# Stage-1 layernorm normalisation moved from VectorE to GpSimd, with a two-slot RSTD

A Trainium2 kernel in raw Bass, reviewed for correctness before it was run.

## The reference

~~~python
import numpy as np
import jax
import jax.numpy as jnp
def _softmax(x, axis=-1):
    return jax.nn.softmax(x, axis=axis)
def _gelu(x):
    return jax.nn.gelu(x, approximate=True)
def _silu(x):
    return jax.nn.silu(x)
def _sigmoid(x):
    return jax.nn.sigmoid(x)
def _layernorm(x, axis=-1, eps=1e-05):
    m = jnp.mean(x, axis=axis, keepdims=True)
    v = jnp.var(x, axis=axis, keepdims=True)
    return (x - m) / jnp.sqrt(v + eps)
def _scatter_add(tgt, idx, src, axis=0):
    return tgt.at[idx].add(src)
def _segment_sum(src, seg, n):
    return jax.ops.segment_sum(src, seg, n)
kernel_name = 'mk_xattn_ffn_d1_seqx_r8_43a415'
def setup_inputs(seed: int=0):
    np.random.seed(seed)
    _w = jnp.asarray
    def _rec_inputs():
        import jax
        import jax.numpy as jnp
        _rk = jax.random.key(seed)
        x = -0.0002928 + 1 * jax.random.normal(jax.random.fold_in(_rk, 1), (128, 64, 128), jnp.float32)
        _lenS = 64 - jax.random.randint(jax.random.fold_in(_rk, 7), (128,), 0, max(1, 64 // 4) + 1, jnp.int32)
        _lenS2 = 64 - jax.random.randint(jax.random.fold_in(_rk, 8), (128,), 0, max(1, 64 // 4) + 1, jnp.int32)
        _ctx_1024P = jax.random.normal(jax.random.fold_in(_rk, 11), (128, 16, 128), jnp.float32)
        _ctx_1024c = jax.random.dirichlet(jax.random.fold_in(_rk, 511), 0.3 * jnp.ones((16,), jnp.float32), (128, 64))
        _ctx_1024t = jnp.einsum('bsk,bkd->bsd', _ctx_1024c, _ctx_1024P)
        _ctx_1024t = _ctx_1024t * jax.lax.rsqrt(jnp.mean(jnp.square(_ctx_1024t)) + 1e-12) * 0.953939
        ctx_1024 = -1.39393e-06 + 0.999914 * (_ctx_1024t + 0.3 * jax.random.normal(jax.random.fold_in(_rk, 611), (128, 64, 128), jnp.float32))
        return (x, ctx_1024)
    x, ctx_1024 = _rec_inputs()
    def _L0_xattn_setup():
        import jax, jax.numpy as jnp
        import numpy as np
        D_MODEL = 128
        NUM_HEADS = 16
        D_K = D_MODEL // NUM_HEADS
        def _split_heads(x, B, S):
            return x.reshape(B, S, NUM_HEADS, D_K).transpose(0, 2, 1, 3)
        key = jax.random.key(seed)
        ks = jax.random.split(key, 12)
        B, S, D = (2, 256, D_MODEL)
        s = 1.0 / np.sqrt(D)
        inp = {'Q': jax.random.normal(ks[0], (B, S, D), jnp.float32), 'K': jax.random.normal(ks[1], (B, S, D), jnp.float32), 'V': jax.random.normal(ks[2], (B, S, D), jnp.float32), 'Wq': jax.random.normal(ks[3], (D, D), jnp.float32) * s, 'bq': jax.random.normal(ks[4], (D,), jnp.float32) * s, 'Wk': jax.random.normal(ks[5], (D, D), jnp.float32) * s, 'bk': jax.random.normal(ks[6], (D,), jnp.float32) * s, 'Wv': jax.random.normal(ks[7], (D, D), jnp.float32) * s, 'bv': jax.random.normal(ks[8], (D,), jnp.float32) * s, 'Wo': jax.random.normal(ks[9], (D, D), jnp.float32) * s, 'bo': jax.random.normal(ks[10], (D,), jnp.float32) * s}
        return inp
    _L0_xattn_all = _L0_xattn_setup()
    _L0_xattn_in = {k: v for k, v in _L0_xattn_all.items() if k in ('Wq', 'bq', 'Wk', 'bk', 'Wv', 'bv', 'Wo', 'bo')}
    del _L0_xattn_all
    def _L0_ffn_setup():
        import jax, jax.numpy as jnp
        import numpy as np
        D_MODEL, D_FF, N_EXP = (128, 512, 8)
        key = jax.random.key(seed)
        ks = jax.random.split(key, 8)
        s = lambda fan_in: 1.0 / np.sqrt(fan_in)
        x = jax.random.normal(ks[0], (4, 256, D_MODEL), dtype=jnp.float32)
        Wr = jax.random.uniform(ks[1], (N_EXP, D_MODEL), jnp.float32, -s(D_MODEL), s(D_MODEL))
        br = jax.random.uniform(ks[2], (N_EXP,), jnp.float32, -s(D_MODEL), s(D_MODEL))
        W1 = jax.random.uniform(ks[3], (N_EXP, D_FF, D_MODEL), jnp.float32, -s(D_MODEL), s(D_MODEL))
        b1 = jax.random.uniform(ks[4], (N_EXP, D_FF), jnp.float32, -s(D_MODEL), s(D_MODEL))
        W2 = jax.random.uniform(ks[5], (N_EXP, D_MODEL, D_FF), jnp.float32, -s(D_FF), s(D_FF))
        b2 = jax.random.uniform(ks[6], (N_EXP, D_MODEL), jnp.float32, -s(D_FF), s(D_FF))
        return {'x': x, 'Wr': Wr, 'br': br, 'W1': W1, 'b1': b1, 'W2': W2, 'b2': b2}
    _L0_ffn_all = _L0_ffn_setup()
    _L0_ffn_in = {k: v for k, v in _L0_ffn_all.items() if k in ('Wr', 'br', 'W1', 'b1', 'W2', 'b2')}
    del _L0_ffn_all
    return {'x': x, 'ctx_1024': ctx_1024, 'L0_xattn_Wq': _L0_xattn_in['Wq'], 'L0_xattn_bq': _L0_xattn_in['bq'], 'L0_xattn_Wk': _L0_xattn_in['Wk'], 'L0_xattn_bk': _L0_xattn_in['bk'], 'L0_xattn_Wv': _L0_xattn_in['Wv'], 'L0_xattn_bv': _L0_xattn_in['bv'], 'L0_xattn_Wo': _L0_xattn_in['Wo'], 'L0_xattn_bo': _L0_xattn_in['bo'], 'L0_ffn_Wr': _L0_ffn_in['Wr'], 'L0_ffn_br': _L0_ffn_in['br'], 'L0_ffn_W1': _L0_ffn_in['W1'], 'L0_ffn_b1': _L0_ffn_in['b1'], 'L0_ffn_W2': _L0_ffn_in['W2'], 'L0_ffn_b2': _L0_ffn_in['b2']}
def reference(x, ctx_1024, L0_xattn_Wq, L0_xattn_bq, L0_xattn_Wk, L0_xattn_bk, L0_xattn_Wv, L0_xattn_bv, L0_xattn_Wo, L0_xattn_bo, L0_ffn_Wr, L0_ffn_br, L0_ffn_W1, L0_ffn_b1, L0_ffn_W2, L0_ffn_b2):
    import jax
    import jax.numpy as jnp
    def _L0_xattn_ref(Q, K, V, Wq, bq, Wk, bk, Wv, bv, Wo, bo):
        import jax, jax.numpy as jnp
        import numpy as np
        D_MODEL = 128
        NUM_HEADS = 16
        D_K = D_MODEL // NUM_HEADS
        def _split_heads(x, B, S):
            return x.reshape(B, S, NUM_HEADS, D_K).transpose(0, 2, 1, 3)
        B, S, D = Q.shape
        q = _split_heads(Q @ Wq.T + bq, B, S)
        k = _split_heads(K @ Wk.T + bk, B, S)
        v = _split_heads(V @ Wv.T + bv, B, S)
        scale = 1.0 / np.sqrt(D_K).astype(np.float32)
        scores = jnp.einsum('bhqd,bhkd->bhqk', q, k) * scale
        probs = jax.nn.softmax(scores, axis=-1)
        out = jnp.einsum('bhqk,bhkd->bhqd', probs, v)
        out = out.transpose(0, 2, 1, 3).reshape(B, S, D)
        return out @ Wo.T + bo
    def _L0_ffn_ref(x, Wr, br, W1, b1, W2, b2):
        import jax, jax.numpy as jnp
        import numpy as np
        D_MODEL, D_FF, N_EXP = (128, 512, 8)
        B, S, D = x.shape
        xf = x.reshape(-1, D)
        logits = xf @ Wr.T + br
        expert_idx = jnp.argmax(logits, axis=-1)
        h = jax.nn.relu(jnp.einsum('td,efd->etf', xf, W1) + b1[:, None, :])
        y = jnp.einsum('etf,edf->etd', h, W2) + b2[:, None, :]
        out = y[expert_idx, jnp.arange(xf.shape[0])]
        return out.reshape(B, S, D)
    x = x + _L0_xattn_ref(_layernorm(x, axis=-1), ctx_1024, ctx_1024, L0_xattn_Wq, L0_xattn_bq, L0_xattn_Wk, L0_xattn_bk, L0_xattn_Wv, L0_xattn_bv, L0_xattn_Wo, L0_xattn_bo)
    x = x + _L0_ffn_ref(_layernorm(x, axis=-1), L0_ffn_Wr, L0_ffn_br, L0_ffn_W1, L0_ffn_b1, L0_ffn_W2, L0_ffn_b2)
    return x
_drawn_inputs = setup_inputs
def setup_inputs(seed=0):
    import zlib
    import numpy as np
    out = dict(_drawn_inputs(seed))
    spreads = {}
    factors = {'L0_xattn_bk': 8.0, 'L0_ffn_b1': 3.258}
    for name, (base, spread) in spreads.items():
        noise = np.random.default_rng([zlib.crc32(name.encode()), seed]).standard_normal(out[name].shape)
        drawn = base * np.exp(spread * noise) if base else spread * noise
        out[name] = jnp.asarray(drawn.astype(out[name].dtype))
    for name, factor in factors.items():
        out[name] = (out[name] * factor).astype(out[name].dtype)
    return out
~~~

## The kernel before

This version passed the check below.

Parts that the change does not touch are left out, as marked.

~~~python
import concourse.bass as bass
from concourse import mybir
from contextlib import ExitStack
import numpy as np
P = 128
D = 128
SEQ = 64
BATCH = 128
TOK = BATCH * SEQ
NT = TOK // P
GT = 4
NG = NT // GT
GW = GT * P
H = 16
DK = D // H
HP = H // 2
E = 8
F = 512
FC = F // P
CAP = TOK + P
NB = TOK // P + E - 1
PADS = NB - TOK // P
ROWS = E * CAP + PADS * P
ST = 8
NS = NT // ST
RR = 8
ID, MU, RS = D, D + 1, D + 2
RW = D + 4
WEW = F + FC + D
EPS = 1e-5
SCALE = float(1.0 / np.sqrt(np.float32(DK)))
C_ID, C_TRI, C_ONE, C_OWN, C_DEN, C_SEL, C_PREF, C_BASE, C_LIM, C_BLK, C_EPS, C_1H, C_END = np.cumsum(
    [0, P, P, P, 2 * DK, GT * 64, GT * P, E, E, NT, NB, 1, ST]).tolist()
(W_Q, W_K, W_V, W_BQ, W_BK, W_O, W_BV, W_BO, W_R, W_BR, W_END) = np.cumsum(
    [0, D, D, D, 1, 1, D, P, D, E, E]).tolist()
def constants():
# ... lines 37 to 41 left out
    for r in range(2):
        half = slice(SEQ * r, SEQ * r + SEQ)
        c[half, C_OWN + DK * r:C_OWN + DK * (r + 1)] = 1
        for t in range(GT):
            for z in range(2):
                c[half, C_DEN + 64 * t + 32 * z + 16 * z + DK * r + t:C_DEN + 64 * t + 32 * z + 16 * z + DK * (r + 1):GT] = 1
    for t in range(GT):
        c[:, C_SEL + P * t:C_SEL + P * (t + 1)] = (p[:, None] // DK == p[None, :] // DK) & (p[:, None] % DK == t)
    c[:, C_PREF:C_PREF + E] = E - np.arange(E)
# ... lines 51 to 57 left out
    ids = np.ascontiguousarray(np.arange(TOK, dtype=np.int32).reshape(NT, P).T)
    return c, pad, ids
L_RD = 6
L_MUL = 7
L_X1 = 8
M_BN = L_X1 + 1
M_MOM = M_BN + ST - 1
M_SEED = 17
M_INV = (18, 19)
M_TR = L_X1 + 2
M_LG = M_TR + 1
M_TOP = 20
M_HOT = 21
M_RANK = 21
M_POS = 22
M_OUT = 22
INV_STEPS = 12
RK = 2 * P + 2 * ST * E
STEPS = NT - ST + M_OUT + ST // 2
class Step:
# ... lines 78 to 80 left out
    def back(self, k):
        q, r = divmod(self.r - k, self.ring)
        return Step(self.it + q if q else self.it, r, self.ring)
    def turn(self, k):
        return self.it * (self.ring // k) + self.r // k + 1
    def batch(self, m):
        if self.r != m % ST:
            return None
        j = self.it - m // ST if m >= ST else self.it
        return None if isinstance(j, int) and not 0 <= j < NS else j
def need(eng, sem, value):
    if not isinstance(value, int) or value > 0:
        eng.wait_ge(sem, value)
def steps(eng, first, last, ring, body, peel=0, tail=0):
    lo = -(-max(first, peel) // ring)
    hi = (last - tail) // ring
    for n in range(first, lo * ring):
# ... lines 98 to 105 left out
        body(Step(n // ring, n % ring, ring))
def each_step(body):
    for n in range(STEPS):
        body(Step(n // ST, n % ST, ST))
def build(nc, x, ctxT, wts, we, w2, con, pad, ids, out):
    f32, i32 = mybir.dt.float32, mybir.dt.int32
    ALU, ACT, AX = mybir.AluOpType, mybir.ActivationFunctionType, mybir.AxisListType
    x_v = x.rearrange("(t p) d -> p t d", p=P)
    rows = nc.dram_tensor("rows", (ROWS, RW), f32).ap()
    ctx = ExitStack()
    with ctx:
        def sb(name, *shape, dt=f32):
            return ctx.enter_context(nc.sbuf_tensor(name, list(shape), dt))
        def sem(name):
            return ctx.enter_context(nc.semaphore(name))
        def sems(name, n):
            return [sem(f"{name}{i}") for i in range(n)]
        X = sb("X", P, NT, RW)
        BIG = sb("BIG", P, 3 * TOK)
        QT = BIG[:, 0:TOK]
        KT = BIG[:, TOK:2 * TOK]
        V = BIG[:, 2 * TOK:3 * TOK]
        C = sb("C", P, C_END)
        ident = C[:, C_ID:C_ID + P]
        W = sb("W", P, W_END)
        WQ, WK, WV, WO, BV = (W[:, a:a + D] for a in (W_Q, W_K, W_V, W_O, W_BV))
        BO = W[:, W_BO:W_BO + D]
        BQK = W[:, W_BQ:W_BQ + 2]
        WR, BR = W[:, W_R:W_R + E], W[:, W_BR:W_BR + E]
        X1T = sb("X1T", P, 4, 2, P)
        STAT2, MS2 = sb("STAT2", P, ST, 6), sb("MS2", P, 4, ST)
        VAR2 = sb("VAR2", P, ST)
        HALF, Y, YY = sb("HALF", P, ST), sb("Y", P, ST), sb("YY", P, ST)
        LG, PREF = sb("LG", P, ST, E), sb("PREF", P, ST, E)
        TOP = sb("TOP", P, ST)
        HOT = sb("HOT", P, ST + 1, E, dt=mybir.dt.bfloat16)
        COUNT = sb("COUNT", P, 2, P, dt=mybir.dt.bfloat16)
        BASE = sb("BASE", P, E)
        POS = sb("POS", P, ST + 1, E)
        DEST = sb("DEST", P, ST)
        STAT, MS = sb("STAT", P, GT, 6), sb("MS", P, 4, GT)
        MV = sb("MV", P, 2, 2, GT)
        SD, RSTD = sb("SD", P, 2, GT), sb("RSTD", P, GT)
        KM = sb("KM", P, 2, HP, GW)
        SB = sb("SB", P, 2, H * SEQ)
        MX = sb("MX", P, 2, H)
        PT = sb("PT", P, 2, HP, P)
        XN = SB[:].rearrange("p r (t d) -> p (r t) d", d=D)[:, 0:2 * GT, :].rearrange("p (r t) d -> p r t d", r=2)
        XNT = SB[:, 1, :].rearrange("p (r w) -> p r w", r=2)
        CT = PT[:].rearrange("p r (k a) d -> p (r k) (a d)", k=2)
        VP = sb("VP", P, 2, 2, HP, 32)
        NUM = sb("NUM", P, 8, P)
        RD = sb("RD", P, 2, P)
        OT = sb("OT", P, 2, P)
        def big(at, *shape):
            n = int(np.prod(shape))
            v = BIG[:, at:at + n]
            if len(shape) == 2:
                v = v.rearrange("p (a b) -> p a b", a=shape[0])
            if len(shape) == 3:
                v = v.rearrange("p (a b c) -> p a b c", a=shape[0], b=shape[1])
            return v, at + n
        at = 0
        PADR, at = big(at, RW)
        CMP, at = big(at, NB * E)
        TE, at = big(at, 6, E)
        TB, at = big(at, 4, NB)
        TABI, at = big(at, 2, NB)
        TABI = TABI[0:1].bitcast(i32)
        WE, at = big(at, E, WEW)
        RT, at = big(at, RR, RW)
        RN, at = big(at, 4, P)
        XT, at = big(at, 2, P)
        km = KM[:].rearrange("p r h k -> p (r h k)")
        W2 = km[:, 0:E * F].rearrange("p (e c d) -> p e c d", e=E, c=FC)
        WS = km[:, E * F:E * F + 4 * WEW].rearrange("p (r f) -> p r f", r=4)
        HT = SB[:, 0, :].rearrange("p (r f) -> p r f", r=2)
        YO = SB[:, 1, :].rearrange("p (r d) -> p r d", r=RR)
        assert at <= 3 * TOK
        IDS = sb("IDS", P, NT, dt=i32)
        DESTI = sb("DESTI", P, ST, dt=i32)
        CNTI = sb("CNTI", 1, E, dt=i32)
        PS = ctx.enter_context(nc.psum_tensor("PS", [P, 8 * 512], f32))
        def bank(k, n=1):
            return PS[:, 512 * k:512 * (k + n)]
        con_in, w_in, ids_in, w2_in = sem("con_in"), sem("w_in"), sem("ids_in"), sem("w2_in")
        x_in, ct_in = sems("x_in", 4), sems("ct_in", 4)
        stat_done, mv_done, sd_done, rstd_done, xn_done = (sem(n) for n in ("stat_done", "mv_done", "sd_done", "rstd_done", "xn_done"))
        xt_done, xnt_ready = sem("xt_done"), sem("xnt_ready")
        q_done, k_done, v_done = sem("q_done"), sem("k_done"), sem("v_done")
        q_kept, k_kept, v_kept = sem("q_kept"), sem("k_kept"), sem("v_kept")
        bo_mm, bo_ready, xb_done = sem("bo_mm"), sem("bo_ready"), sem("xb_done")
        zeroed = sem("zeroed")
        km_in = sems("km_in", 2)
# ... lines 200 to 213 left out
        base_carry = sem("base_carry")
        routed, sent = sems("routed", 4), sem("sent")
        padr_in, pads_out = sem("padr_in"), sem("pads_out")
        cnt_ready, tab_step, tab_ready = sem("cnt_ready"), sem("tab_step"), sem("tab_ready")
# ... lines 218 to 223 left out
        def _(sp):
            def load_group(s):
                def go(before):
                    if before:
                        sp.wait_ge(stat_done, s.n - 3)
                    sp.dma_start(X[:, bass.ds(s.n * GT, GT), 0:D], x_v[:, bass.ds(s.n * GT, GT), :]).then_inc(x_in[s.r], 16)
                    if isinstance(s.n, int) and s.n == 0:
                        sp.dma_start(C[:], con).then_inc(con_in, 16)
                        sp.dma_start(W[:], wts).then_inc(w_in, 16)
                        sp.dma_start(IDS[:], ids).then_inc(ids_in, 16)
                    if before:
                        sp.wait_ge(v_done, s.n - 3)
                        sp.wait_ge(k_done, s.n - 3)
                    sp.dma_start(CT[:, s.r, :], ctxT[:, bass.ds(s.n * GW, GW)]).then_inc(ct_in[s.r], 16)
                go(not isinstance(s.n, int) or s.n >= 4)
            steps(sp, 0, NG, 4, load_group, peel=4)
            sp.wait_ge(zeroed, 2)
            def spread(s):
                sp.wait_ge(q_kept, s.n + 1)
                sp.sem_inc(spread_go, 1)
                need(sp, s_done, GT * (s.n - 1))
                sp.sem_inc(spread_go, 1)
                at = bass.ds(s.n * GW, GW)
                for g in range(2):
                    for j in range(HP):
                        own = slice(SEQ * g + DK * j, SEQ * g + DK * (j + 1))
                        sp.dma_start(KM[own, s.r, j, :], KT[own, at]).then_inc(km_in[s.r], 16)
            steps(sp, 0, NG, 2, spread, peel=2)
            sp.wait_ge(s_done, NT)
            sp.dma_start(W2, w2).then_inc(w2_in, 16)
            sp.wait_ge(vp_done, NT)
            for r in range(2):
                sp.wait_ge(km_in[r], 16 * H * (NG // 2))
            sp.dma_start(PADR[:], pad).then_inc(padr_in, 16)
            sp.dma_start(WE[:], we).then_inc(we_in, 16)
            sp.wait_ge(padr_in, 16)
            for k in range(PADS):
                sp.dma_start(rows[E * CAP + k * P:E * CAP + (k + 1) * P, :], PADR[:]).then_inc(pads_out, 16)
            sp.wait_ge(cnt_ready, 1)
            for e in range(E):
                end = sp.value_load(CNTI[0:1, e:e + 1], min_val=0, max_val=ROWS - P)
                sp.dma_start(rows[bass.ds(end, P), :], PADR[:]).then_inc(pads_out, 16)
            sp.wait_ge(tab_ready, 1)
            sp.wait_ge(pads_out, 16 * (PADS + E))
            def load_block(s):
                whole = not isinstance(s.n, int)
                if whole or s.n < NB:
                    row = sp.value_load(TABI[0:1, 0, bass.ds(s.n, 1)], min_val=0, max_val=ROWS - P)
                    if isinstance(s.n, int) and s.n == 0:
                        for q in range(4):
                            sp.wait_ge(routed[q], 16 * NT // 4)
                    need(sp, y_out[s.r], 16 * s.it)
                    sp.dma_start(RT[:, s.r, :], rows[bass.ds(row, P), :]).then_inc(rt_in[s.r], 16)
            steps(sp, 0, NB, RR, load_block, peel=RR)
        @block.gpsimd
        def _(pool):
            nc.gpsimd.memset(KM[:], 0.0).then_inc(zeroed, 1)
            nc.gpsimd.memset(VP[:], 0.0).then_inc(zeroed, 1)
            pool.wait_ge(ids_in, 16)
            nc.gpsimd.tensor_copy(X[:, :, ID:ID + 1].bitcast(i32), IDS[:].unsqueeze(2)).then_inc(id_done, 1)
            nc.gpsimd.memset(X[:, :, RS + 1:RW], 0.0).then_inc(id_done, 1)
            pool.wait_ge(bo_ready, 1)
            def add_bias(s):
                pool.wait_ge(xn_done, s.n + 1)
                g = X[:, bass.ds(s.n * GT, GT), 0:D]
                nc.gpsimd.tensor_tensor(g, g, BO.unsqueeze(1).to_broadcast([P, GT, D]), ALU.add).then_inc(xb_done, 1)
            steps(pool, 0, NG, 2, add_bias)
            pool.wait_ge(v_kept, NG)
            pool.wait_ge(zeroed, 2)
            pool.wait_ge(id_done, 2)
            last_row, last_token = pool.to_reg(ROWS - 1), pool.to_reg(TOK - 1)
            def newton(j, first, last):
                for k in range(first, last):
                    turn, part = divmod(k, 4)
                    if part == 0:
                        op = nc.gpsimd.tensor_tensor(YY[:], Y[:], Y[:], ALU.mult)
                    elif part == 1:
                        op = nc.gpsimd.tensor_tensor(YY[:], YY[:], HALF[:], ALU.mult)
                    elif part == 2:
                        op = nc.gpsimd.tensor_tensor(YY[:], C[:, C_1H:C_1H + ST], YY[:], ALU.subtract)
                    else:
                        end = Y[:] if turn < INV_STEPS // 4 - 1 else X[:, bass.ds(j * ST, ST), RS]
                        op = nc.gpsimd.tensor_tensor(end, YY[:], Y[:], ALU.mult)
                    op.then_inc(inv_step, 1)
                    pool.wait_ge(inv_step, INV_STEPS * j + k + 1)
            def masks(s):
                if s.n < NT:
                    t = s
                    need(pool, od_done, t.n - 1)
                    for z in range(2):
                        dst = VP[:, t.r % 2].rearrange("p b (c z) m -> p (b c) z m", z=2)[:, :, z, 16 * z:16 * z + 16].rearrange("p g (r w) -> p g r w", w=DK)
                        v = V[:, bass.ds(t.n * P, P)].rearrange("p (g z w) -> p g z w", z=2, w=DK)[:, :, z, :].unsqueeze(2).to_broadcast([P, 8, 2, DK])
                        own = C[:, C_OWN:C_OWN + 2 * DK].rearrange("p (r w) -> p r w", w=DK).unsqueeze(1).to_broadcast([P, 8, 2, DK])
                        last = nc.gpsimd.tensor_tensor(dst, v, own, ALU.mult)
                    last.then_inc(vp_done, 1)
                j = s.batch(M_OUT)
                if j is not None:
                    pool.wait_ge(dest_done, j + 1)
                    for q in range(4):
                        need(pool, routed[q], 16 * (ST // 4) * j)
                    pool.sem_inc(sent, 1)
                    nc.gpsimd.tensor_copy(DESTI[:], DEST[:]).then_inc(desti_done, 1)
                    pool.wait_ge(desti_done, j + 1)
                    pool.sem_inc(sent, 1)
                j = s.batch(M_INV[0])
                if j is not None:
                    pool.wait_ge(seed_step, 4 * j + 4)
                    newton(j, 0, 6)
                j = s.batch(M_INV[1])
                if j is not None:
                    newton(j, 6, INV_STEPS)
                for t in range(ST):
                    j = s.batch(M_OUT + t // 2)
                    if j is not None:
                        pool.sem_inc(sent, 1)
                        nc.gpsimd.indirect_dma_start(
                            out=rows, out_offset=bass.IndirectOffsetOnAxis(ap=DESTI[:, t:t + 1], axis=0),
                            in_=X[:, j * ST + t, :], in_offset=None,
                            bounds_check=last_row, oob_is_err=False).then_inc(routed[t % 4], 16)
            each_step(masks)
            def home(s):
                pool.wait_ge(yo_ready, s.n + 1)
                pool.sem_inc(sent, 1)
                nc.gpsimd.indirect_dma_start(
                    out=out, out_offset=bass.IndirectOffsetOnAxis(ap=RT[:, s.r, ID:ID + 1].bitcast(i32), axis=0),
                    in_=YO[:, s.r, :], in_offset=None, bounds_check=last_token, oob_is_err=False).then_inc(y_out[s.r], 16)
            steps(pool, 0, NB, RR, home)
            for r in range(RR):
                pool.wait_ge(y_out[r], 16 * len(range(r, NB, RR)))
        @block.scalar
        def _(act):
            act.wait_ge(con_in, 16)
            def root(n, dst, src, slots, mv, sd, rstd):
                need(act, rstd, n + 1 - slots)
                act.wait_ge(mv, n + 1)
                nc.scalar.activation(dst, src, ACT.Sqrt, bias=C[:, C_EPS:C_EPS + 1]).then_inc(sd, 1)
            def keep(t):
                whole = not isinstance(t.n, int)
                if whole or t.n < NG:
                    root(t.n, SD[:, t.r, :], MV[:, t.r, 1, :], 2, mv_done, sd_done, rstd_done)
                if not whole and t.n < 1:
                    return
                s = t.back(1)
                act.wait_ge(xt_done, s.n + 1)
                need(act, q_done, s.n - 1)
                nc.scalar.copy(XNT[:, s.r, :], bank(s.r)).then_inc(xnt_ready, 1)
                if isinstance(s.n, int) and s.n == 0:
                    act.wait_ge(w_in, 16)
                act.wait_ge(k_done, s.n + 1)
                nc.scalar.activation(KT[:, bass.ds(s.n * GW, GW)], bank(4 + s.r), ACT.Identity, bias=BQK[:, 1:2]).then_inc(k_kept, 1)
                act.wait_ge(v_done, s.n + 1)
                nc.scalar.copy(V[:, bass.ds(s.n * GW, GW)], bank(6 + s.r)).then_inc(v_kept, 1)
                act.wait_ge(q_done, s.n + 1)
                nc.scalar.activation(QT[:, bass.ds(s.n * GW, GW)], bank(2 + s.r), ACT.Identity, bias=BQK[:, 0:1]).then_inc(q_kept, 1)
            steps(act, 0, NG + 1, 2, keep, peel=4, tail=1)
            def softmax(s):
                n = s.n
# ... lines 381 to 392 left out
                        nc.scalar.copy(X1T[:, i].rearrange("p t d -> p (t d)"), bank(6)[:, 2 * P:4 * P]).then_inc(x1t_ready, 1)
                if 1 <= n < NT + 1:
                    act.wait_ge(pt_done, 2 * (n - 1) + 2)
                    nc.scalar.copy(PT[:, (n - 1) % 2, 4:8, :].rearrange("p a b -> p (a b)"), bank(4)).then_inc(pt_ready, 1)
                if n < NT:
                    act.wait_ge(sub_done, n + 1)
                    nc.scalar.activation(SB[:, n % 2, :], SB[:, n % 2, :], ACT.Exp, scale=SCALE).then_inc(exp_done, 1)
            each_step(softmax)
            act.wait_ge(we_in, 16)
            act.wait_ge(tab_ready, 1)
            def ffn(s):
                whole = not isinstance(s.n, int)
                if whole or 1 <= s.n < NB + 1:
                    b = s.back(1)
                    act.wait_ge(bx_done, b.n + 1)
                    need(act, h_done, b.n - 1)
                    nc.scalar.copy(XT[:, b.r % 2, :], bank(b.r % 2)[:, 0:P]).then_inc(bxt_ready, 1)
                if whole or s.n < NB:
                    need(act, h_done, s.n - 3)
                    need(act, yx_done, s.n - 3)
                    ex = act.value_load(TABI[0:1, 1, bass.ds(s.n, 1)], min_val=0, max_val=E - 1)
                    nc.scalar.copy(WS[:, s.r % 4, :], WE[:, bass.ds(ex, 1), :].rearrange("p e f -> p (e f)")).then_inc(ws_ready, 1)
                if whole or s.n >= 2:
                    b = s.back(2)
                    act.wait_ge(hb_done, b.n + 1)
                    nc.scalar.activation(HT[:, b.r % 2, :], HT[:, b.r % 2, :], ACT.Relu).then_inc(h_ready, 1)
            steps(act, 0, NB + 2, RR, ffn, peel=RR, tail=2)
        @block.vector
        def _(dve):
            def moments(n, st, ms, mean, var, half, gap, mv, var_read):
                m0, m1, v0, v1 = (st[:, :, k] for k in (1, 4, 2, 5))
                need(dve, mv, n)
                nc.vector.tensor_tensor(ms[:, 0, :], m0, m1, ALU.add)
                nc.vector.tensor_tensor(ms[:, 1, :], v0, v1, ALU.add)
                nc.vector.tensor_tensor(ms[:, 2, :], m0, m1, ALU.subtract).then_inc(half, 1)
                dve.wait_ge(half, n + 1)
                need(dve, *var_read)
                nc.vector.tensor_scalar(mean, ms[:, 0, :], 0.5, None, ALU.mult)
                nc.vector.scalar_tensor_tensor(ms[:, 3, :], ms[:, 2, :], 0.25, ms[:, 2, :], ALU.mult, ALU.mult).then_inc(gap, 1)
                dve.wait_ge(gap, n + 1)
                nc.vector.scalar_tensor_tensor(var, ms[:, 1, :], 1.0 / D, ms[:, 3, :], ALU.mult, ALU.add).then_inc(mv, 1)
            def inverse(n, inv, root, sd, rstd, done):
                need(dve, done, n)
                dve.wait_ge(sd, n + 1)
                nc.vector.reciprocal(inv, root).then_inc(rstd, 1)
                dve.wait_ge(rstd, n + 1)
            def normalise(dst, src, mean, inv):
                return nc.vector.tensor_scalar(dst, src, mean, inv, ALU.subtract, ALU.mult)
            def stage1(s):
                whole = not isinstance(s.n, int)
                if whole or s.n < NG:
                    dve.wait_ge(x_in[s.r], 16 * (s.it + 1))
                    xg = X[:, bass.ds(s.n * GT, GT), 0:D]
                    need(dve, half_done, s.n)
                    for t in range(GT):
                        last = nc.vector.bn_stats(STAT[:, t, :], xg[:, t, :])
                    last.then_inc(stat_done, 1)
                    dve.wait_ge(stat_done, s.n + 1)
                    need(dve, xn_done, s.n - 1)
                    moments(s.n, STAT, MS, MV[:, s.r % 2, 0, :], MV[:, s.r % 2, 1, :], half_done, gap_done, mv_done, (sd_done, s.n - 1))
                if whole or 1 <= s.n < NG + 1:
                    b = s.back(1)
                    need(dve, xt_done, b.n - 1)
                    xb = X[:, bass.ds(b.n * GT, GT), 0:D]
                    inverse(b.n, RSTD[:], SD[:, b.r % 2, :], sd_done, rstd_done, xn_done)
                    for t in range(GT):
                        last = normalise(XN[:, b.r % 2, t, :], xb[:, t, :], MV[:, b.r % 2, 0, t:t + 1], RSTD[:, t:t + 1])
                    last.then_inc(xn_done, 1)
                if not whole and s.n == 1:
                    dve.wait_ge(w_in, 16)
                    dve.wait_ge(bo_mm, 1)
                    nc.vector.tensor_tensor(BO, bank(7)[:, 0:D], BO, ALU.add).then_inc(bo_ready, 1)
                    dve.wait_ge(wr_mm, 1)
                    nc.vector.scalar_tensor_tensor(WR, bank(7)[:, D:D + E], -1.0 / D, WR, ALU.mult, ALU.add).then_inc(wr_ready, 1)
            steps(dve, 0, NG + 1, 4, stage1, peel=4, tail=1)
            nc.vector.memset(HOT[:, ST, :], 0.0).then_inc(zero_row, 1)
            nc.vector.tensor_copy(COUNT[:].rearrange("p a b -> p (a b)"), C[:, C_TRI:C_TRI + 2 * P]).then_inc(zero_row, 1)
            nc.vector.tensor_copy(BASE[:], C[:, C_BASE:C_BASE + E]).then_inc(base_carry, 1)
            def stage3_early(s):
                j = s.batch(M_TOP)
                if j is not None:
                    need(dve, dest_done, j)
                    need(dve, hot_done, j)
                    dve.wait_ge(lgp_done, 4 * j + 4)
                    dve.wait_ge(inv_step, INV_STEPS * (j + 1))
                    nc.vector.tensor_tensor(PREF[:], bank(7)[:, 2 * P + ST * E * (j % 2):2 * P + ST * E * (j % 2 + 1)].rearrange("p (t e) -> p t e", e=E),
                                            X[:, bass.ds(j * ST, ST), RS:RS + 1].to_broadcast([P, ST, E]), ALU.mult).then_inc(scaled, 1)
                    dve.wait_ge(scaled, j + 1)
                    nc.vector.tensor_tensor(LG[:], PREF[:], BR.unsqueeze(1).to_broadcast([P, ST, E]), ALU.add).then_inc(lg_ready, 1)
                    dve.wait_ge(lg_ready, j + 1)
                    nc.vector.tensor_reduce(TOP[:], LG[:], axis=AX.X, op=ALU.max).then_inc(top_done, 1)
                    dve.wait_ge(top_done, j + 1)
                    nc.vector.tensor_tensor(PREF[:], LG[:], TOP[:].unsqueeze(2).to_broadcast([P, ST, E]), ALU.is_ge).then_inc(eq_done, 1)
                j = s.batch(M_HOT)
                if j is not None:
                    dve.wait_ge(eq_done, j + 1)
                    nc.vector.tensor_tensor(LG[:], PREF[:], C[:, C_PREF:C_PREF + E].unsqueeze(1).to_broadcast([P, ST, E]), ALU.mult).then_inc(pref_done, 1)
                    dve.wait_ge(pref_done, j + 1)
                    nc.vector.tensor_reduce(TOP[:], LG[:], axis=AX.X, op=ALU.max).then_inc(best_done, 1)
                    dve.wait_ge(best_done, j + 1)
                    need(dve, rank_done, j)
                    need(dve, posm_done, j)
                    nc.vector.tensor_tensor(HOT[:, 0:ST, :], LG[:], TOP[:].unsqueeze(2).to_broadcast([P, ST, E]), ALU.is_ge).then_inc(hot_done, 1)
                j = s.batch(M_POS)
                if j is not None:
                    dve.wait_ge(rank_done, j + 1)
                    dve.wait_ge(base_carry, j + 1)
                    dve.wait_ge(hot_done, j + 1)
                    need(dve, posm_done, j)
                    nc.vector.tensor_tensor(POS[:], bank(7)[:, RK:RK + (ST + 1) * E].rearrange("p (t e) -> p t e", e=E),
                                            BASE[:].unsqueeze(1).to_broadcast([P, ST + 1, E]), ALU.add).then_inc(pos_done, 1)
                    dve.wait_ge(pos_done, j + 1)
                    nc.vector.tensor_copy(BASE[:], POS[:, ST, :]).then_inc(base_carry, 1)
                    nc.vector.tensor_tensor(LG[:], POS[:, 0:ST, :], HOT[:, 0:ST, :], ALU.mult).then_inc(posm_done, 1)
                    dve.wait_ge(posm_done, j + 1)
                    need(dve, desti_done, j)
                    nc.vector.tensor_reduce(DEST[:], LG[:], axis=AX.X, op=ALU.add).then_inc(dest_done, 1)
            def stage2(s):
# ... lines 511 to 513 left out
                if n < NT:
                    dve.wait_ge(s_done, n + 1)
                    nc.vector.tensor_reduce(MX[:, n % 2, :], sc, axis=AX.X, op=ALU.max).then_inc(mx_done, 1)
                g, late = divmod(n - L_RD, GT)
                if late == 0 and 0 <= g < NG:
                    dve.wait_ge(od_done, GT * g + GT)
                    nc.vector.reciprocal(RD[:, g % 2, :], bank(5)[:, P * (g % 2):P * (g % 2) + P]).then_inc(rd_done, 1)
                if n < NT:
                    dve.wait_ge(mx_done, n + 1)
                    need(dve, pt_done, 2 * (n - 1))
                    nc.vector.tensor_tensor(SB[:, n % 2].rearrange("p (h k) -> p h k", h=H), sc,
                                            MX[:, n % 2, :].unsqueeze(2).to_broadcast([P, H, SEQ]), ALU.subtract).then_inc(sub_done, 1)
                need(dve, rdx_done, min(n - L_MUL + 1, NT))
                need(dve, wo_done, min(n - L_X1 + 1, NT))
# ... lines 528 to 535 left out
                if 0 <= m < NT:
                    dve.wait_ge(num_kept, m + 1)
                    nc.vector.tensor_tensor(OT[:, m % 2, :], bank(7)[:, 0:P], NUM[:, m % 8, :], ALU.mult).then_inc(ot_ready, 1)
                m = n - L_X1
                if 0 <= m < NT:
                    nc.vector.tensor_tensor(X[:, m, 0:D], bank(7)[:, P:2 * P], X[:, m, 0:D], ALU.add).then_inc(x1_done, 1)
                stage3_late(s)
            def stage3_late(s):
                for t in range(ST):
                    j = s.batch(M_BN + t)
                    if j is not None:
                        if isinstance(s.n, int):
                            dve.wait_ge(x1_done, j * ST + t + 1)
                        x1 = X[:, bass.ds(j * ST + t, 1), 0:D].rearrange("p a d -> p (a d)")
                        nc.vector.bn_stats(STAT2[:, t, :], x1).then_inc(stat2, 1)
                j = s.batch(M_MOM)
                if j is not None:
                    dve.wait_ge(stat2, ST * j + ST)
                    moments(j, STAT2, MS2, X[:, bass.ds(j * ST, ST), MU], VAR2[:], half2, gap2, mv2, (inv_step, INV_STEPS * j))
                j = s.batch(M_SEED)
                if j is not None:
# ... lines 557 to 560 left out
                    dve.wait_ge(seed_step, 4 * j + 2)
                    nc.vector.tensor_scalar(Y[:].bitcast(i32), YY[:].bitcast(i32), -1.0, float(0x5f3759df), ALU.mult, ALU.add).then_inc(seed_step, 1)
                    dve.wait_ge(seed_step, 4 * j + 3)
                    nc.vector.tensor_scalar(HALF[:], VAR2[:], 0.5, None, ALU.mult).then_inc(seed_step, 1)
                    dve.wait_ge(seed_step, 4 * j + 4)
            dve.wait_ge(xb_done, NG)
            each_step(stage2)
            for r in range(2):
                dve.wait_ge(km_in[r], 16 * H * (NG // 2))
            dve.wait_ge(vp_done, NT)
            dve.wait_ge(base_carry, NS + 1)
            nc.vector.tensor_copy(CNTI[:], BASE[0:1, :]).then_inc(cnt_ready, 1)
            made = [0]
            def link(ins):
                made[0] += 1
                ins.then_inc(tab_step, 1)
                dve.wait_ge(tab_step, made[0])
            def row(k):
                return TE[0:1, k, :]
            link(nc.vector.tensor_tensor(row(0), BASE[0:1, :], C[0:1, C_BASE:C_BASE + E], ALU.subtract))
            cm = CMP[0:1, 0:E * NT].rearrange("p (e m) -> p e m", e=E)
            link(nc.vector.tensor_tensor(cm, row(0).unsqueeze(2).to_broadcast([1, E, NT]),
                                         C[0:1, C_LIM:C_LIM + NT].unsqueeze(1).to_broadcast([1, E, NT]), ALU.is_gt))
            link(nc.vector.tensor_reduce(row(1), cm, axis=AX.X, op=ALU.add))
            src, dst = 1, 2
            for d in (1, 2, 4):
                link(nc.vector.tensor_copy(TE[0:1, dst, 0:d], TE[0:1, src, 0:d]))
                link(nc.vector.tensor_tensor(TE[0:1, dst, d:E], TE[0:1, src, d:E], TE[0:1, src, 0:E - d], ALU.add))
                src, dst = dst, dst + 1
            past = CMP[0:1, :].rearrange("p (i e) -> p i e", e=E)
            link(nc.vector.tensor_tensor(past, C[0:1, C_BLK:C_BLK + NB].unsqueeze(2).to_broadcast([1, NB, E]),
                                         row(src).unsqueeze(1).to_broadcast([1, NB, E]), ALU.is_ge))
            link(nc.vector.tensor_reduce(TB[0:1, 0, :], past, axis=AX.X, op=ALU.add))
            link(nc.vector.tensor_tensor(past, past, row(1).unsqueeze(1).to_broadcast([1, NB, E]), ALU.mult))
            link(nc.vector.tensor_reduce(TB[0:1, 1, :], past, axis=AX.X, op=ALU.add))
            link(nc.vector.tensor_tensor(TB[0:1, 2, :], C[0:1, C_BLK:C_BLK + NB], TB[0:1, 1, :], ALU.subtract))
            link(nc.vector.tensor_scalar(TB[0:1, 1, :], TB[0:1, 0, :], float(CAP), None, ALU.mult))
            link(nc.vector.scalar_tensor_tensor(TB[0:1, 3, :], TB[0:1, 2, :], float(P), TB[0:1, 1, :], ALU.mult, ALU.add))
            link(nc.vector.tensor_copy(TABI[:, 0, :], TB[0:1, 3, :]))
            link(nc.vector.tensor_scalar(TB[0:1, 2, :], TB[0:1, 0, :], float(E - 1), None, ALU.min))
            nc.vector.tensor_copy(TABI[:, 1, :], TB[0:1, 2, :]).then_inc(tab_ready, 1)
            def ffn(s):
                whole = not isinstance(s.n, int)
                if whole or s.n < NB:
                    need(dve, bx_done, s.n - 3)
                    dve.wait_ge(rt_in[s.r], 16 * (s.it + 1))
                    nc.vector.tensor_scalar(RN[:, s.r % 4, :], RT[:, s.r, 0:D], RT[:, s.r, MU:MU + 1], RT[:, s.r, RS:RS + 1],
                                            ALU.subtract, ALU.mult).then_inc(rn_done, 1)
                if whole or 2 <= s.n < NB + 2:
                    b = s.back(2)
# ... lines 611 to 626 left out
        def _(pe):
            pe.wait_ge(con_in, 16)
            pe.wait_ge(w_in, 16)
            nc.tensor.matmul(bank(7)[:, 0:D], BV, WO, start=True, stop=True).then_inc(bo_mm, 1)
            pe.wait_ge(bo_ready, 1)
            nc.tensor.matmul(bank(7)[:, D:D + E], C[:, C_ONE:C_ONE + P], WR, start=True, stop=True).then_inc(wr_mm, 1)
            def stage1(s):
                pe.wait_ge(ct_in[s.r], 16 * (s.it + 1))
                need(pe, k_kept, s.n - 1)
                nc.tensor.matmul(bank(4 + s.r % 2), WK, CT[:, s.r, :], start=True, stop=True).then_inc(k_done, 1)
                pe.wait_ge(xn_done, s.n + 1)
                need(pe, xnt_ready, s.n - 1)
                for t in range(GT):
                    last = nc.tensor.transpose(bank(s.r % 2)[:, t * P:(t + 1) * P], XN[:, s.r % 2, t, :], ident)
                last.then_inc(xt_done, 1)
                need(pe, v_kept, s.n - 1)
                if isinstance(s.n, int) and s.n == 1:
                    pe.wait_ge(bo_ready, 1)
                    pe.wait_ge(wr_ready, 1)
                for b in range(2 * GT):
# ... lines 647 to 654 left out
            steps(pe, 0, NG, 4, stage1, peel=4)
            pe.wait_ge(q_kept, NG)
            pe.wait_ge(v_kept, NG)
            ones = C[:, C_DEN:C_DEN + 64 * GT].rearrange("p (t z m) -> p t z m", t=GT, z=2)
            def transposes(n, half):
# ... lines 660 to 755 left out
            pe.wait_ge(pt_ready, 2 * NT)
            pe.wait_ge(rd_done, NG)
            pe.wait_ge(w2_in, 16)
            pe.wait_ge(tab_ready, 1)
# ... lines 760 to 792 left out
def kernel(x, ctx_1024, L0_xattn_Wq, L0_xattn_bq, L0_xattn_Wk, L0_xattn_bk, L0_xattn_Wv, L0_xattn_bv,
# ... lines 794 to 815 left out
    args = [nc.dram_tensor("in_" + k, a.shape, mybir.dt.from_np(a.dtype), kind="ExternalInput").ap()
            for k, a in arrays.items()]
    out = nc.dram_tensor("out", (TOK, D), mybir.dt.float32, kind="ExternalOutput").ap()
# ... lines 819 to 822 left out
~~~

## The change

The first stage keeps the moments and the reciprocal on the Vector engine and hands the four per-tile `tensor_scalar` normalisations of each group to GpSimd, which already added the output bias to the same rows. `RSTD` gets a second slot so that the Vector engine can run ahead by a group. GpSimd now waits on `rstd_done` and `xt_done`, writes `XN`, raises `xn_done`, and then adds `BO` into `X`. This should shorten the Vector engine's share of stage 1.

~~~diff
--- before.py
+++ after.py
@@ -144,9 +144,9 @@
         POS = sb("POS", P, ST + 1, E)
         DEST = sb("DEST", P, ST)
         STAT, MS = sb("STAT", P, GT, 6), sb("MS", P, 4, GT)
         MV = sb("MV", P, 2, 2, GT)
-        SD, RSTD = sb("SD", P, 2, GT), sb("RSTD", P, GT)
+        SD, RSTD = sb("SD", P, 2, GT), sb("RSTD", P, 2, GT)
         KM = sb("KM", P, 2, HP, GW)
         SB = sb("SB", P, 2, H * SEQ)
         MX = sb("MX", P, 2, H)
         PT = sb("PT", P, 2, HP, P)
@@ -281,14 +281,23 @@
             nc.gpsimd.memset(VP[:], 0.0).then_inc(zeroed, 1)
             pool.wait_ge(ids_in, 16)
             nc.gpsimd.tensor_copy(X[:, :, ID:ID + 1].bitcast(i32), IDS[:].unsqueeze(2)).then_inc(id_done, 1)
             nc.gpsimd.memset(X[:, :, RS + 1:RW], 0.0).then_inc(id_done, 1)
-            pool.wait_ge(bo_ready, 1)
-            def add_bias(s):
-                pool.wait_ge(xn_done, s.n + 1)
+            def normalise(s):
+                pool.wait_ge(rstd_done, s.n + 1)
+                pool.sem_inc(sent, 1)
+                need(pool, xt_done, s.n - 1)
+                pool.sem_inc(sent, 1)
+                for t in range(GT):
+                    row = X[:, bass.ds(s.n * GT + t, 1), 0:D].rearrange("p a d -> p (a d)")
+                    last = nc.gpsimd.tensor_scalar(XN[:, s.r % 2, t, :], row, MV[:, s.r % 2, 0, t:t + 1], RSTD[:, s.r % 2, t:t + 1],
+                                                   ALU.subtract, ALU.mult)
+                last.then_inc(xn_done, 1)
+                if isinstance(s.n, int) and s.n == 0:
+                    pool.wait_ge(bo_ready, 1)
                 g = X[:, bass.ds(s.n * GT, GT), 0:D]
                 nc.gpsimd.tensor_tensor(g, g, BO.unsqueeze(1).to_broadcast([P, GT, D]), ALU.add).then_inc(xb_done, 1)
-            steps(pool, 0, NG, 2, add_bias)
+            steps(pool, 0, NG, 2, normalise, peel=2)
             pool.wait_ge(v_kept, NG)
             pool.wait_ge(zeroed, 2)
             pool.wait_ge(id_done, 2)
             last_row, last_token = pool.to_reg(ROWS - 1), pool.to_reg(TOK - 1)
@@ -431,14 +440,11 @@
                 nc.vector.scalar_tensor_tensor(ms[:, 3, :], ms[:, 2, :], 0.25, ms[:, 2, :], ALU.mult, ALU.mult).then_inc(gap, 1)
                 dve.wait_ge(gap, n + 1)
                 nc.vector.scalar_tensor_tensor(var, ms[:, 1, :], 1.0 / D, ms[:, 3, :], ALU.mult, ALU.add).then_inc(mv, 1)
             def inverse(n, inv, root, sd, rstd, done):
-                need(dve, done, n)
+                need(dve, *done)
                 dve.wait_ge(sd, n + 1)
                 nc.vector.reciprocal(inv, root).then_inc(rstd, 1)
-                dve.wait_ge(rstd, n + 1)
-            def normalise(dst, src, mean, inv):
-                return nc.vector.tensor_scalar(dst, src, mean, inv, ALU.subtract, ALU.mult)
             def stage1(s):
                 whole = not isinstance(s.n, int)
                 if whole or s.n < NG:
                     dve.wait_ge(x_in[s.r], 16 * (s.it + 1))
@@ -451,14 +457,9 @@
                     need(dve, xn_done, s.n - 1)
                     moments(s.n, STAT, MS, MV[:, s.r % 2, 0, :], MV[:, s.r % 2, 1, :], half_done, gap_done, mv_done, (sd_done, s.n - 1))
                 if whole or 1 <= s.n < NG + 1:
                     b = s.back(1)
-                    need(dve, xt_done, b.n - 1)
-                    xb = X[:, bass.ds(b.n * GT, GT), 0:D]
-                    inverse(b.n, RSTD[:], SD[:, b.r % 2, :], sd_done, rstd_done, xn_done)
-                    for t in range(GT):
-                        last = normalise(XN[:, b.r % 2, t, :], xb[:, t, :], MV[:, b.r % 2, 0, t:t + 1], RSTD[:, t:t + 1])
-                    last.then_inc(xn_done, 1)
+                    inverse(b.n, RSTD[:, b.r % 2, :], SD[:, b.r % 2, :], sd_done, rstd_done, (xn_done, b.n - 1))
                 if not whole and s.n == 1:
                     dve.wait_ge(w_in, 16)
                     dve.wait_ge(bo_mm, 1)
                     nc.vector.tensor_tensor(BO, bank(7)[:, 0:D], BO, ALU.add).then_inc(bo_ready, 1)
~~~

## The check

The check is the build for the chip, then a run in the instruction-level simulator with its race detector on. The run must end, and the outputs must be finite and agree with the reference within bounds. The ways it can end:

A. it passes
B. a data race: two accesses to the same memory (SBUF, PSUM or DRAM) that nothing orders, a PSUM bank conflict among them
C. a semaphore race: a wait that different increments can meet, or an increment or clear that is not ordered with a wait and can change what the wait sees
D. deadlock or hang: instructions wait on each other for ever, whether the build finds the cycle, the simulator stops, or the run times out
E. NaN or inf turns up in an output or on the way
F. wrong values: finite, but they differ from the reference by more than the check allows
G. a read of memory that was never written or still holds another tile's data, or an access out of bounds
H. the build refuses the kernel: no space, an operand or instruction that the hardware rules do not allow, or a check of the builder such as low-precision accumulation
I. the chip stops the program with an error

## The review, before the run

Sizes: NT = 64, GT = 4, NG = 16. The Vector engine runs ring 4 and GpSimd ring 2. Both `b.r % 2` and `s.r % 2` equal the group's parity, so both engines pick the same slot.

**RSTD.** The Vector engine writes slot n%2 in `inverse` and GpSimd reads it after `pool.wait_ge(rstd_done, s.n + 1)`. Reuse is guarded by `(xn_done, b.n - 1)`, meaning groups up to n-2 are normalised, which is the slot's previous user. The dropped `dve.wait_ge(rstd, n + 1)` only served a Vector read that is gone.

**MV mean.** `moments(n)` overwrites slot n%2 after `need(dve, xn_done, s.n - 1)`, so GpSimd has finished n-2. The mean write precedes reciprocal n in the Vector engine's order, so `rstd_done` covers it.

**SD.** ACT still waits `rstd_done >= n-1` before reusing a slot. Safe.

**XN (aliases `SB[:, 0]`).** GpSimd writes slot n%2 after `need(pool, xt_done, s.n - 1)`, so PE's transposes of n-2 are done. PE reads after `pe.wait_ge(xn_done, s.n + 1)`. Only the last of four writes increments, as with `vp_done` in `masks`. The stage-2 write of `SB` follows `dve.wait_ge(xb_done, NG)` and `s_done`, so it comes after all 16 groups.

**X.** The load reaches GpSimd through `x_in`, the Vector engine's `bn_stats`, then `rstd_done`. The same chain puts `bn_stats` before the in-place bias add.

**Place of least trust.** GpSimd reads X rows in four `tensor_scalar` instructions, then `tensor_tensor(g, g, BO...)` overwrites the same rows with no wait on `xn_done`. This is a write after a read on one engine. By the Trainium skill's "GPSIMD Engine Reference", each core serves its own 16 partitions and starts the next instruction when its share of the last is done. The stale-read hazard there needs partitions written by a different core, and here the row and g partitions match. A detector that treats every pair on one engine as unordered would object. The old code shows no adjacent unwaited pair of this kind to settle it; its explicit Vector waits of this kind are covered by other waits too. There is no read after write: BO and X are written elsewhere, and XN is not read by GpSimd.

**Start-up and deadlock.**
- GpSimd group 0 needs `rstd_done >= 1`, raised at Vector step 1 with no `xn_done` requirement.
- `bo_ready` comes later in that same step and needs only `w_in` and `bo_mm`. GpSimd waits for it after raising `xn_done` for group 0, so nothing closes a cycle.
- Vector step 2 needs `xn_done >= 1`, already reachable.
- In general `moments(n)` needs normalise(n-2), which needs reciprocal(n-2) from step n-1 and transposes through n-4. All dependencies point backwards.
- `peel=2` makes n = 0, 1 static, so `need` skips values -1 and 0. The loop starts with threshold 1.

**Counts.** `xn_done`, `rstd_done` and `xb_done` each reach 16, with one incrementing engine each. No visible code waits on `sent`, which gains 32. The wait, `sem_inc`, engine-instruction pattern already orders the `DESTI` copy.

**Shapes and build.** The row AP merges a size-1 dim, as the existing `bn_stats` input does; the register-held offset has a precedent in `WE`. Both pointer scalars are fp32 [P,1] in SBUF, with no PSUM operand on GpSimd. RSTD grows by 16 bytes per partition, and a rough sum of the visible buffers leaves a few KiB. GpSimd `tensor_scalar` with two pointer scalars is new here, a small build risk. In the visible code `inverse` has no other caller and the removed helper no other user.

**Numerics.** Same two fp32 operations in the same order; the bias is still added after normalisation.

A 0.68, B 0.18, C 0.02, D 0.03, E 0.01, F 0.02, G 0.01, H 0.04, I 0.01

Forecast: A

## The result

The version failed with a data race.

~~~text
RaceCondition: Single-core race (core 0)
WRITE(X) without proper synchronization with prior op READ(X) which is Pool instruction #10, but this WRITE is only synchronized with Pool instructions through #4.
Prior Instruction I-1002 :  PL TensorScalarPtr out=[dt.float32@SB_set:[[2048, 128], [1, 128]]] in=[dt.float32@X_set:[[8448, 128], [1, 128]], dt.float32@MV_set:[[16, 128], [1, 1]], dt.float32@RSTD_set:[[8, 128], [1, 1]]] op0=AluOpType.subtract reverse0=False op1=AluOpType.mult reverse1=False apply_transpose=False is_tensor_scalar_addr=False is_scalar_tensor_tensor=False is_tensor_tensor_scan=False negate_second_output=False 
Current Instruction I-1007 :  PL TensorTensor wait:S[bo_ready]>=1 out=[dt.float32@X_set:[[8448, 128], [132, 4], [1, 128]]] in=[dt.float32@X_set:[[8448, 128], [132, 4], [1, 128]], dt.float32@W_set+642:[[786, 128], [0, 4], [1, 128]]] op=AluOpType.add  update:S[xb_done]++1
~~~

## The repair

A later version passed the same check. Against the failing version:

~~~diff
--- before.py
+++ after.py
@@ -276,33 +276,34 @@
                     sp.dma_start(RT[:, s.r, :], rows[bass.ds(row, P), :]).then_inc(rt_in[s.r], 16)
             steps(sp, 0, NB, RR, load_block, peel=RR)
         @block.gpsimd
         def _(pool):
             nc.gpsimd.memset(KM[:], 0.0).then_inc(zeroed, 1)
             nc.gpsimd.memset(VP[:], 0.0).then_inc(zeroed, 1)
             pool.wait_ge(ids_in, 16)
             nc.gpsimd.tensor_copy(X[:, :, ID:ID + 1].bitcast(i32), IDS[:].unsqueeze(2)).then_inc(id_done, 1)
             nc.gpsimd.memset(X[:, :, RS + 1:RW], 0.0).then_inc(id_done, 1)
-            def normalise(s):
-                pool.wait_ge(rstd_done, s.n + 1)
-                pool.sem_inc(sent, 1)
-                need(pool, xt_done, s.n - 1)
-                pool.sem_inc(sent, 1)
-                for t in range(GT):
-                    row = X[:, bass.ds(s.n * GT + t, 1), 0:D].rearrange("p a d -> p (a d)")
-                    last = nc.gpsimd.tensor_scalar(XN[:, s.r % 2, t, :], row, MV[:, s.r % 2, 0, t:t + 1], RSTD[:, s.r % 2, t:t + 1],
-                                                   ALU.subtract, ALU.mult)
-                last.then_inc(xn_done, 1)
-                if isinstance(s.n, int) and s.n == 0:
-                    pool.wait_ge(bo_ready, 1)
-                g = X[:, bass.ds(s.n * GT, GT), 0:D]
-                nc.gpsimd.tensor_tensor(g, g, BO.unsqueeze(1).to_broadcast([P, GT, D]), ALU.add).then_inc(xb_done, 1)
-            steps(pool, 0, NG, 2, normalise, peel=2)
+            def normalise(n):
+                if n < NG:
+                    pool.wait_ge(rstd_done, n + 1)
+                    need(pool, xt_done, n - 1)
+                    for t in range(GT):
+                        last = nc.gpsimd.tensor_scalar(XN[:, n % 2, t, :], X[:, n * GT + t, 0:D], MV[:, n % 2, 0, t:t + 1],
+                                                       RSTD[:, n % 2, t:t + 1], ALU.subtract, ALU.mult)
+                    last.then_inc(xn_done, 1)
+                if n >= 1:
+                    if n == 1:
+                        pool.wait_ge(bo_ready, 1)
+                    pool.wait_ge(xn_done, n)
+                    g = X[:, (n - 1) * GT:n * GT, 0:D]
+                    nc.gpsimd.tensor_tensor(g, g, BO.unsqueeze(1).to_broadcast([P, GT, D]), ALU.add).then_inc(xb_done, 1)
+            for n in range(NG + 1):
+                normalise(n)
             pool.wait_ge(v_kept, NG)
             pool.wait_ge(zeroed, 2)
             pool.wait_ge(id_done, 2)
             last_row, last_token = pool.to_reg(ROWS - 1), pool.to_reg(TOK - 1)
             def newton(j, first, last):
                 for k in range(first, last):
                     turn, part = divmod(k, 4)
                     if part == 0:
                         op = nc.gpsimd.tensor_tensor(YY[:], Y[:], Y[:], ALU.mult)
~~~

## Why

**The pair.** Both instructions run on GpSimd. The prior one is a `TensorScalarPtr` that reads `X_set`, `MV_set` and `RSTD_set` with no offset printed, so it is the normalisation of group 0, t = 0. The current one is a `TensorTensor` that reads and writes four rows of `X_set` and carries `wait:S[bo_ready]>=1`. That wait is issued only under `s.n == 0`, so this is group 0's bias add. The two overlap in X's row 0: the first reads it and the second overwrites it.

**What should order them.** The changed code has

`last.then_inc(xn_done, 1)`

and then, after the group-0 wait on `bo_ready`,

`nc.gpsimd.tensor_tensor(g, g, BO.unsqueeze(1).to_broadcast([P, GT, D]), ALU.add)`.

No GpSimd wait on `xn_done` stands between them. The only wait there is `bo_ready`, and it does not help. The Vector engine raises `bo_ready` in its step 1, after `inverse` for group 0. In that step `need(dve, xn_done, s.n - 1)` asks for 0 and `(xn_done, b.n - 1)` asks for -1, so both are skipped. `bo_ready` can therefore rise before any normalisation has finished. The message says as much: the write "is only synchronized with Pool instructions through #4", while the read is #10. How the tool numbers Pool instructions is not settled here.

From group 1 on there is no wait at all between the four reads and the overwrite, so the same gap recurs in every group. The run reported only the first.

**How it arose.** Before the change the Vector engine read X and raised `xn_done`, and `add_bias` opened with `pool.wait_ge(xn_done, s.n + 1)`. Moving the normalisation onto GpSimd made the reader and the overwriter one engine, and that wait went with the move. The detector does not take program order on GpSimd as completion of the earlier read.

**The repair.** The curing line is `pool.wait_ge(xn_done, n)` in front of the `tensor_tensor` for group n-1. `xn_done` reaches n only when the last normalisation of group n-1 completes. Only the fourth `tensor_scalar` increments, and this version passes, so the detector accepts that completion for the three earlier ones as well. The wait makes the add start after the reads have completed, so it orders the accesses and does more than quiet the check. It cannot hang on itself, because GpSimd issues the increment earlier in its own order.

Putting the bias one group behind means the four instructions of group n stand between the increment and the wait. That shortens the stall and is not needed for ordering. `range(NG + 1)` with the `n < NG` and `n >= 1` guards follows from the lag and still gives 16 increments of `xb_done`. Waiting for `bo_ready` at `n == 1` follows from it too.

Full unrolling in place of `steps(..., peel=2)`, the plain `X[:, n * GT + t, 0:D]` index and the two removed `pool.sem_inc(sent, 1)` lines do not bear on this race. Whether the build would need them for some other reason is not settled.

The smallest change would be `pool.wait_ge(xn_done, s.n + 1)` just before the `tensor_tensor` in the rolled version (not run).

## On a chip

Nothing shown demonstrates harm on a chip. The Trainium skill's "GPSIMD Engine Reference" says each core serves its own 16 partitions of every instruction and starts the next once its share of the last is finished; both instructions here touch X in matching partitions, so by inference this overwrite would follow the read within each core. That rests on the page and the code only; no chip run is shown.

## The review in hindsight

The review found the exact pair under "Place of least trust", writing that the add "overwrites the same rows with no wait on `xn_done`", and still forecast A with B at 0.18. The step that went wrong was answering with chip behaviour ("here the row and g partitions match") a question that the race detector decides. It named a detector that would object, but judged it likelier that matching partitions on one engine would pass.

It then set aside the evidence in the code: "its explicit Vector waits of this kind are covered by other waits too". For `STAT` and `RSTD` the covering waits are also the Vector engine waiting on its own increments. `need(dve, half_done, s.n)` before `bn_stats` overwrites `STAT` is backed by `dve.wait_ge(half, n + 1)`, and `need(dve, done, n)` before the reciprocal is backed by `need(dve, xn_done, s.n - 1)`. At the old code's last step, s.n = 16, `moments` does not run, so the wait in `inverse` is what covers the re-use of `RSTD`.

GpSimd also waits for itself, after every `newton` instruction and on `desti_done`. A passing version with this many self-waits pointed to B. The checks of slots, counts and deadlock held up against the message.

## What to carry to other kernels

When work moves from one engine to another, list every semaphore wait that used to separate the two engines and ask what orders those accesses now that they share one. This check wants a wait or an explicit drain that covers the reader's completion before a compute instruction overwrites what was read, even when reader and writer are both on GpSimd in program order. For a wait on some other semaphore, check whether its producer is ordered after the read's completion; the producer of `bo_ready` was not. Judge a race-detector check by the waits in the code, and keep the argument about what the chip would do separate.
